# A change to a kernel

A Trainium2 kernel in Tile for eight cores. Each change is traced through the code before it is run; then its result is given, and at the end why.

## The inputs

From the reference program:

~~~python
kernel_name = 'mk_adj_resnorm_d4_adj_r2_e2d566'
~~~

The reference program's inputs, by name, type and shape, before any split over the cores:

~~~text
x: bfloat16 [4096, 128]
adj: bfloat16 [4096, 4096]
L0_gnn_W_in: bfloat16 [128, 128]
L0_gnn_W_out: bfloat16 [128, 128]
L1_gnn_t: bfloat16 [1]
L1_gnn_alpha: bfloat16 [1]
L1_gnn_W: bfloat16 [128, 128]
L1_gnn_b: bfloat16 [128]
L2_gnn_W0: bfloat16 [3, 128, 128]
L2_gnn_b0: bfloat16 [128]
L2_gnn_W1: bfloat16 [3, 128, 128]
L2_gnn_b1: bfloat16 [128]
L3_gnn_beta1: bfloat16 [1]
L3_gnn_beta2: bfloat16 [1]
~~~

## The kernel

This version passes the check below.

~~~python
import heapq
from concourse import mybir
import concourse.bass as bass
from concourse.masks import make_identity
F32 = mybir.dt.float32
BF = mybir.dt.bfloat16
OP = mybir.AluOpType
ACT = mybir.ActivationFunctionType
AX = mybir.AxisListType
NC = 8
N = 4096
R = N // NC
H = 128
NT = R // 128
EPS = 1e-5
SHIFT = 20.0
BETA_MAX = 18.0
PIECE = 0.53
LAND = {2: 1.8, 3: 2.6}
def input_shard_spec():
    return {"adj": (("core_a", "core_b", "hbm"), None)}
def kernel(tc, ins, outs):
    nc = tc.nc
    with tc.sbuf_pool(name="persist", bufs=1) as sb, tc.sbuf_pool(name="work", bufs=4) as wk, \
            tc.psum_pool(name="psum", bufs=1) as ps:
        _body(tc, nc, ins, outs, sb, wk, ps)
class Line:
    def __init__(self):
        self.now, self.n, self.heap = 0.0, 0, []
    def add(self, gen, after=0.0):
        self.n += 1
        heapq.heappush(self.heap, (self.now + after, self.n, gen))
    def run(self):
        while self.heap:
            self.now, _, gen = heapq.heappop(self.heap)
            try:
                self.add(gen, next(gen))
            except StopIteration:
                pass
def _body(tc, nc, ins, outs, sb, wk, ps):
    ps2 = tc.psum_pool(name="psum_small", bufs=1)
    psq = ps2.__enter__()
    adj, x = ins["adj"], ins["x"]
    ve, ac, pe, gp = nc.vector, nc.scalar, nc.tensor, nc.gpsimd
    def acc(name, dt=F32, w=512):
        return ps.tile([128, w], dt, name=name, tag="acc", bufs=4)
    def pq_(name, dt=F32, w=512):
        return psq.tile([128, w], dt, name=name, tag="pq", bufs=3)
    def tp_(name, dt=BF, w=512):
        return psq.tile([128, w], dt, name=name, tag="tp", bufs=1)
    A = [sb.tile([128, NT, R], BF, name=f"A{c}") for c in range(NC)]
    AT = sb.tile([128, NT, NC, R], BF, name="AT")
    X0 = sb.tile([128, NC, NT, H], BF, name="X0")
    xo = sb.tile([128, NT, H], BF, name="xo")
    ident = sb.tile([128, 128], BF, name="ident")
    make_identity(nc, ident[:])
    for c in range(NC):
        if c == 1:
            pid = nc.sync.partition_id()
            nc.sync.dma_start(out=xo[:], in_=x[bass.ds(pid * R, R), :].rearrange("(p t) f -> p t f", t=NT))
        if c == 0:
            for u in range(0, NT, 2):
                nc.sync.dma_start(out=A[0][:, u:u + 2, :],
                                  in_=adj[:, 0:R].rearrange("(p t) j -> p t j", t=NT)[:, u:u + 2, :])
            continue
        if c == NC - 2:
            nc.sync.dma_start(out=X0[:], in_=x.rearrange("(c p t) f -> p c t f", c=NC, t=NT))
        nc.sync.dma_start(out=A[c][:],
                          in_=adj[:, c * R:(c + 1) * R].rearrange("(p t) j -> p t j", t=NT))
    def wload(name, ap):
        w = sb.tile([128, H], BF, name=name)
        nc.sync.dma_start(out=w[:], in_=ap)
        return w
    Win = wload("Win", ins["L0_gnn_W_in"][:, :])
    Wout = wload("Wout", ins["L0_gnn_W_out"][:, :])
    W1n = wload("W1n", ins["L1_gnn_W"][:, :])
    sc = sb.tile([128, 3], BF, name="sc")
    for i, nm in enumerate(["L1_gnn_alpha", "L3_gnn_beta1", "L3_gnn_beta2"]):
        nc.sync.dma_start(out=sc[:, i:i + 1], in_=ins[nm][:].unsqueeze(0).to_broadcast([128, 1]))
    b1bc = wload("b1bc", ins["L1_gnn_b"][:].unsqueeze(0).to_broadcast([128, H]))
    Wc = [[wload(f"Wc{l}{k}", ins[f"L2_gnn_W{l}"][k, :, :]) for k in range(3)] for l in range(2)]
    cb = []
    for l in range(2):
        t = sb.tile([1, H], BF, name=f"cb{l}")
        nc.sync.dma_start(out=t[:], in_=ins[f"L2_gnn_b{l}"][:].unsqueeze(0))
        cb.append(t)
    onesrow = sb.tile([1, 128], BF, name="onesrow")
    ve.memset(onesrow[:], 1.0)
    mhalf = sb.tile([128, 2], F32, name="mhalf")
    gp.memset(mhalf[:], -0.5)
    def gbuf(name):
        return [sb.tile([128, NC, 258], BF, name=f"{name}{q}") for q in range(NT)]
    ga, gb_, gc = (gbuf(n) for n in ("ga", "gb", "gc"))
    G1, G2, GT, GH, GT2 = ([g[:, :, 0:H] for g in l] for l in (ga, gb_, gc, ga, gb_))
    GA = [[g[:] for g in l] for l in (gc, ga)]
    FO = [g[:, :, 0:2 * H].rearrange("p c (t f) -> p c t f", t=2) for g in gb_[:2]]
    PA = sb.tile([128, NC, R + 8], BF, name="PA")
    RA = sb.tile([128, NC, R + 8], BF, name="RA")
    nsem = 1 + 4 * 8
    with tc.collective(replica_groups=[list(range(NC))],
                       shared_outs=[g[:] for g in ga + gb_ + gc + [RA]], sems=nsem) as cc:
        semi = iter(cc.sems)
        link = [cc, semi]
        line = Line()
        arrive = {}
        def send(dst, src, key=None):
            if key is not None:
                arrive[key] = line.now + LAND[len(key[0])]
            cc, semi = link
            s = next(semi)
            inc = cc.remote_dma_broadcast_einops(dst, src, remote_sem=s, repeat="R p f -> S p R f")
            cc.wait_inc(s, inc, acquire=[dst])
        rs = sb.tile([128, NT, NC], F32, name="rs")
        with tc.manual_schedule(engines={mybir.EngineType.PE, mybir.EngineType.DVE, mybir.EngineType.Activation}):
            warm = acc("warm")
            for _ in range(16):
                pe.matmul(warm[:, 0:128], lhsT=ident[:], rhs=ident[:], start=True, stop=True)
            yps = {}
            def l0_mm(it, c):
                if it not in yps:
                    yps[it] = acc(f"yp{it}")
                for q in range(NT):
                    pe.matmul(yps[it][:, 0:128], lhsT=X0[:, c, q, :], rhs=AT[:, q, c, it * 128:(it + 1) * 128],
                              start=(q, c) == (0, 0), stop=(q, c) == (NT - 1, NC - 1))
            for c in range(NC):
                if c == NC - 1:
                    for k in range(NC - 1):
                        l0_mm(0, k)
                pts = [(tp_ if t == 3 else pq_)(f"pt{c}_{t}", BF) for t in range(NT)]
                if c == 0:
                    for t in range(NT):
                        for it in range(2):
                            pe.transpose(pts[t][:, it * 128:(it + 1) * 128], A[c][:, it, t:R:NT], ident[:])
                for t in range(NT):
                    pt = pts[t]
                    for it in range(2 if c == 0 else 0, NT):
                        pe.transpose(pt[:, it * 128:(it + 1) * 128], A[c][:, it, t:R:NT], ident[:])
                    csl = PA[:, c, R + 2 * t:R + 2 * t + 2].bitcast(F32)
                    if t % 2:
                        ac.activation(AT[:, t, c, :], pt[:], ACT.Copy, accum_out=csl)
                    else:
                        ve.tensor_scalar(AT[:, t, c, :], pt[:], 1.0, None, op0=OP.mult, op1=OP.add, accum_out=csl)
                pp = acc(f"pp{c}")
                for it in range(NT):
                    pe.matmul(pp[:], lhsT=xo[:, it, :], rhs=A[c][:, it, :], start=it == 0, stop=it == NT - 1)
                ac.activation(PA[:, c, 0:R], pp[:], ACT.Copy)
                for t in range(NT):
                    junk = wk.tile([128, R], BF, name="junk", bufs=2)
                    ve.tensor_scalar(junk[:], A[c][:, t, :], 1.0, None, op0=OP.mult, op1=OP.add,
                                     accum_out=rs[:, t, c:c + 1])
        s = next(semi)
        inc = cc.remote_dma_broadcast_einops(RA[:], PA[:], remote_sem=s, rearrange="R p S f -> S p R f")
        cc.wait_inc(s, inc, acquire=[RA[:]])
        scf = sb.tile([128, 3], F32, name="scf")
        ve.tensor_copy(out=scf[:], in_=sc[:])
        alpha = scf[:, 0:1]
        om_alpha = sb.tile([128, 1], F32, name="om_alpha")
        ve.tensor_scalar(om_alpha[:], alpha, -1.0, 1.0, op0=OP.mult, op1=OP.add)
        deg = sb.tile([128, NT], F32, name="deg")
        ve.tensor_reduce(deg[:], rs[:], axis=AX.X, op=OP.add)
        def guarded_recip(dst, d, cmp, tag):
            z = wk.tile([128, NT], F32, name=f"z{tag}")
            ve.tensor_scalar(z[:], d, 0.0, None, op0=cmp)
            u = wk.tile([128, NT], F32, name=f"u{tag}")
            if cmp == OP.is_le:
                ve.scalar_tensor_tensor(u[:], d, 0.0, z[:], op0=OP.max, op1=OP.add)
            else:
                ve.tensor_tensor(u[:], d, z[:], op=OP.add)
            ve.reciprocal(dst, u[:])
            return z
        rrow = sb.tile([128, NT], F32, name="rrow")
        guarded_recip(rrow[:], deg[:], OP.is_le, "r")
        inv1 = sb.tile([128, NT], F32, name="inv1")
        od = sb.tile([128, NT], F32, name="od")
        ve.tensor_scalar(od[:], deg[:], alpha, om_alpha[:], op0=OP.mult, op1=OP.add)
        z1 = guarded_recip(inv1[:], od[:], OP.is_equal, "o")
        ve.tensor_scalar(z1[:], z1[:], -1.0, 1.0, op0=OP.mult, op1=OP.add)
        ve.tensor_tensor(inv1[:], inv1[:], z1[:], op=OP.mult)
        cdeg = sb.tile([128, NT], F32, name="cdeg")
        ve.tensor_reduce(cdeg[:], RA[:, :, R:R + 8].bitcast(F32).rearrange("p r t -> p t r"), axis=AX.X, op=OP.add)
        rcol = sb.tile([128, NT], F32, name="rcol")
        guarded_recip(rcol[:], cdeg[:], OP.is_le, "c")
        def ln_stats(v, mv):
            st = wk.tile([128, 6], F32, name="st")
            ve.bn_stats(st[:], v)
            yield 0.33
            ve.bn_aggr(mv, st[:])
            yield 0.2
        def layernorm(v, dst):
            mv = wk.tile([128, 2], F32, name="mv")
            yield from ln_stats(v, mv[:])
            va = wk.tile([128, 1], F32, name="va")
            ve.tensor_scalar(va[:], mv[:, 1:2], EPS, None, op0=OP.add)
            yield 0.2
            rstd = wk.tile([128, 1], F32, name="rstd")
            gp.tensor_tensor(rstd[:], va[:], mhalf[:, 0:1], op=OP.pow)
            yield 0.7
            ve.tensor_scalar(dst, v, mv[:, 0:1], rstd[:], op0=OP.subtract, op1=OP.mult)
            yield 0.3
        def transposed(dst, src, scale=None, bank=None):
            p = tp_("tp", BF, 128)[:, 0:128] if bank is None else bank[:, 256:320].bitcast(BF)
            pe.transpose(p, src, ident[:])
            if scale is None:
                ac.activation(dst, p, ACT.Copy)
            else:
                ac.activation(dst, p, ACT.Copy, scale=scale)
        X1 = sb.tile([128, NT, H], BF, name="X1")
        X1T = sb.tile([128, NT, 128], BF, name="X1T")
        W1T = sb.tile([128, H], BF, name="W1T")
        def l0_main():
            for it in range(NT):
                for c in range(NC - 1 if it == 0 else 0, NC):
                    l0_mm(it, c)
                    yield PIECE / 2
                line.add(l0_tail(it, yps[it]), 0.15)
            yield from main()
        def l0_tail(it, yp):
            yT = wk.tile([128, 128], BF, name="yT")
            ac.activation(yT[:], yp[:, 0:128], ACT.Copy)
            yield 0.5
            p1 = pq_("p1")
            pe.matmul(p1[:, 0:128], lhsT=yT[:], rhs=Win[:], start=True, stop=True)
            yield 0.3
            v = wk.tile([128, H], F32, name="v0")
            ve.scalar_tensor_tensor(v[:], p1[:, 0:128], rrow[:, it:it + 1], xo[:, it, :], op0=OP.mult, op1=OP.add)
            while line.now < 4.0:
                yield 0.2
            p2 = pq_("p2")
            for r in range(NC):
                pe.matmul(p2[:, 0:128], lhsT=RA[:, r, it:R:NT], rhs=Wout[:], start=r == 0, stop=r == NC - 1)
            yield 0.7
            v2 = wk.tile([128, H], F32, name="v2")
            ve.scalar_tensor_tensor(v2[:], p2[:, 0:128], rcol[:, it:it + 1], v[:], op0=OP.mult, op1=OP.add)
            yield 0.3
            yield from layernorm(v2[:], X1[:, it, :])
            send(G1[it], X1[:, it, :], ("G1", it))
            transposed(X1T[:, it, :], X1[:, it, :], om_alpha[:])
        transposed(W1T[:], W1n[:])
        def prod(G, key, tag, feat_major, emit, pre=None):
            p = [acc(f"{tag}{it}") for it in range(NT)]
            todo = {it: list(range(NT)) for it in range(NT)}
            pq = {}
            while todo:
                pick = [(it, q) for it in todo for q in todo[it] if line.now >= arrive.get((key, q), 1e9)]
                if not pick:
                    yield 0.05
                    continue
                it, q = pick[0]
                first, last = len(todo[it]) == NT, len(todo[it]) == 1
                todo[it].remove(q)
                if last and pre:
                    pq[it] = pq_("pq")[:, 0:128]
                    pre(it, pq[it])
                for c in range(NC):
                    a = AT[:, q, c, it * 128:(it + 1) * 128]
                    g = G[q][:, c, :]
                    pe.matmul(p[it][:, 0:128], lhsT=g if feat_major else a, rhs=a if feat_major else g,
                              start=first and c == 0, stop=last and c == NC - 1)
                    if c % 4 == 3:
                        yield PIECE / 2
                if last:
                    del todo[it]
                    line.add(emit(it, p[it], pq.get(it)), 0.18)
        X2 = sb.tile([128, NT, H], BF, name="X2")
        X2T = sb.tile([128, NT, 128], BF, name="X2T")
        def pre1(it, pq):
            pe.matmul(pq, lhsT=X1T[:, it, :], rhs=W1T[:], start=True, stop=False)
        def emit1(it, p, pq):
            y = wk.tile([128, 128], BF, name="y1")
            ve.tensor_scalar(y[:], p[:, 0:128], alpha, None, op0=OP.mult)
            yield 0.33
            pe.matmul(pq, lhsT=y[:], rhs=W1T[:], start=False, stop=True)
            yield 0.26
            v = wk.tile([128, H], F32, name="v0")
            ve.scalar_tensor_tensor(v[:], pq, inv1[:, it:it + 1], b1bc[:], op0=OP.mult, op1=OP.add)
            yield 0.33
            v2 = wk.tile([128, H], F32, name="v2")
            ve.scalar_tensor_tensor(v2[:], v[:], 0.0, X1[:, it, :], op0=OP.max, op1=OP.add)
            yield 0.33
            yield from layernorm(v2[:], X2[:, it, :])
            send(G2[it], X2[:, it, :], ("G2", it))
            yield 0.2
            transposed(X2T[:, it, :], X2[:, it, :])
        Hh = sb.tile([128, NT, H], BF, name="Hh")
        HhT = sb.tile([128, NT, 128], BF, name="HhT")
        def cheb(l, Gin, kin, Gt, kt, xT, tail):
            T1 = sb.tile([128, NT, H], BF, name=f"T1_{l}")
            T1T = sb.tile([128, NT, 128], BF, name=f"T1T_{l}")
            def emit_a(it, p, _):
                ve.tensor_copy(out=T1[:, it, :], in_=p[:, 0:128])
                yield 0.25
                send(Gt[it], T1[:, it, :], (kt, it))
                yield 0.2
                transposed(T1T[:, it, :], T1[:, it, :])
            def pre_b(it, pq):
                pe.matmul(pq, lhsT=onesrow[:], rhs=cb[l][:], start=True, stop=False)
                pe.matmul(pq, lhsT=xT[:, it, :], rhs=Wc[l][0][:], start=False, stop=False)
                pe.matmul(pq, lhsT=T1T[:, it, :], rhs=Wc[l][1][:], start=False, stop=False)
            def emit_b(it, p, pq):
                t2 = wk.tile([128, 128], BF, name="t2")
                ve.scalar_tensor_tensor(t2[:], p[:, 0:128], 2.0, xT[:, it, :], op0=OP.mult, op1=OP.subtract)
                yield 0.33
                pe.matmul(pq, lhsT=t2[:], rhs=Wc[l][2][:], start=False, stop=True)
                yield 0.26
                m = wk.tile([128, H], F32, name="em")
                ac.activation(m[:], pq, ACT.Relu, scale=-1.0)
                yield 0.3
                e = wk.tile([128, H], F32, name="ee")
                ac.activation(e[:], m[:], ACT.Exp, scale=-1.0)
                yield 0.01
                yield from tail(it, pq, e, p)
            yield from prod(Gin, kin, f"ca{l}_", False, emit_a)
            yield from prod(Gt, kt, f"cb{l}_", True, emit_b, pre_b)
        def tail_h(it, pq, e, p):
            r = wk.tile([128, H], F32, name="er")
            ve.tensor_scalar(r[:], pq, 0.0, -1.0, op0=OP.max, op1=OP.add)
            yield 0.41
            ve.tensor_tensor(Hh[:, it, :], e[:], r[:], op=OP.add)
            yield 0.25
            send(GH[it], Hh[:, it, :], ("GH", it))
            yield 0.2
            transposed(HhT[:, it, :], Hh[:, it, :])
        XN = [sb.tile([128, NT, 258], BF, name=f"XN{l}") for l in range(2)]
        XB = [sb.tile([128, NT, 128], BF, name=f"XB{l}") for l in range(2)]
        epsrow = sb.tile([128, 2], F32, name="epsrow")
        gp.memset(epsrow[:, 0:1], 0.0)
        gp.memset(epsrow[:, 1:2], EPS)
        bh = sb.tile([128, 1], F32, name="bh")
        ve.tensor_scalar(bh[:], scf[:, 1:2], float(H) ** -0.5, None, op0=OP.mult)
        for l in range(2):
            gp.memset(XN[l][:, :, 256:258], 1.0)
        mine = {}
        def attn_send(l, it, xn, bank):
            p = bank[:, 256:320].bitcast(BF)
            pe.transpose(p, xn, ident[:])
            yield 0.25
            ac.activation(XN[l][:, it, 0:128], p, ACT.Copy, scale=float(H) ** -0.5 if l == 0 else 1.0)
            yield 0.3
            send(GA[l][it], XN[l][:, it, :], (f"GA{l}", it))
            if l == 0:
                ac.activation(XB[l][:, it, :], p, ACT.Copy, scale=bh[:])
            else:
                ve.tensor_scalar(XB[l][:, it, :], XN[l][:, it, 0:128], scf[:, 2:3], None, op0=OP.mult)
            mine[l, it] = line.now + 0.3
        def tail_x3(it, pq, e, p):
            r = wk.tile([128, H], F32, name="er")
            ve.scalar_tensor_tensor(r[:], pq, 0.0, X2[:, it, :], op0=OP.max, op1=OP.add)
            yield 0.41
            v = wk.tile([128, H], F32, name="v2")
            ve.tensor_tensor(v[:], r[:], e[:], op=OP.add)
            yield 0.33
            mv = wk.tile([128, 2], F32, name="mv")
            yield from ln_stats(v[:], mv[:])
            ab = wk.tile([128, 2], F32, name="ab")
            ve.scalar_tensor_tensor(ab[:], mv[:, 1:2].to_broadcast([128, 2]), 1e-24 * EPS / H, epsrow[:],
                                    op0=OP.max, op1=OP.add)
            yield 0.2
            rs2 = wk.tile([128, 2], F32, name="rs2")
            gp.tensor_tensor(rs2[:], ab[:], mhalf[:], op=OP.pow)
            yield 0.85
            xn = wk.tile([128, H], BF, name="xn")
            ve.tensor_scalar(xn[:], v[:], mv[:, 0:1], rs2[:, 0:1], op0=OP.subtract, op1=OP.mult)
            nb = wk.tile([128, 1], F32, name="nb")
            ve.tensor_scalar(nb[:], mv[:, 0:1], rs2[:, 1:2], -1.0, op0=OP.mult, op1=OP.mult)
            yield 0.25
            ac.activation(XN[0][:, it, 128:256], v[:], ACT.Identity, bias=nb[:], scale=rs2[:, 1:2])
            yield 0.05
            yield from attn_send(0, it, xn[:], p)
        def masks():
            for g in range(NC):
                q, c = g // 2, 4 * (g % 2)
                for u in range(0, 4, 2):
                    ve.tensor_scalar(A[g][:, u:u + 2, :], AT[:, q, c + u:c + u + 2, :], 0.0, 1e-30,
                                     op0=OP.is_gt, op1=OP.max)
                    yield 1.1
        def main():
            yield from prod(G1, "G1", "a1_", True, emit1, pre1)
            line.add(masks(), 2.0)
            yield from cheb(0, G2, "G2", GT, "T1", X2T, tail_h)
            yield from cheb(1, GH, "GH", GT2, "T2", HhT, tail_x3)
            yield from attn((tail_a, tail_b))
        X4 = sb.tile([128, NT, H], BF, name="X4")
        scores = {}
        def score_bank():
            if not scores:
                ps2.__exit__(None, None, None)
                scores["ctx"] = tc.psum_pool(name="psum_scores", bufs=1, reuse_waits="tile")
                scores["pool"] = scores["ctx"].__enter__()
            return scores["pool"]
        def attn(tails):
            po, Ps, done = {}, {}, {}
            groups = [(0, h, g) for h in range(2) for g in range(NC)]
            groups += [(1, 0, g) for g in range(4)] + [(1, 1, 0), (1, 1, 1)] + [(1, 0, g) for g in range(4, 8)]
            groups += [(1, 1, g) for g in range(2, 8)]
            act_free = 0.0
            def score(n):
                l, h, g = groups[n]
                q, c = g // 2, 4 * (g % 2)
                s_ = score_bank().tile([128, 4, 256], F32, name="s", tag="s", bufs=2)
                for k in range(4):
                    pe.matmul(s_[:, k, :], lhsT=GA[l][q][:, c + k, 0:128], rhs=XB[l][:, 2 * h:2 * h + 2, :],
                              start=True, stop=True)
                return s_
            def soft(n, s_):
                l, h, g = groups[n]
                e = wk.tile([128, 4, 256], BF, name="e", bufs=3)
                P = wk.tile([128, 4, 256], BF, name="P", bufs=4)
                parts = 2 if n >= len(groups) - 2 else 1
                for u in range(parts):
                    k = slice(4 // parts * u, 4 // parts * (u + 1))
                    ac.activation(e[:, k, :], s_[:, k, :], ACT.Exp, bias=-SHIFT)
                    yield 1.05 / parts
                    if u == 0 and parts == 2:
                        continue
                    for w in range(parts):
                        k = slice(4 // parts * w, 4 // parts * (w + 1))
                        ve.tensor_tensor(P[:, k, :], e[:, k, :], A[g][:, k, 256 * h:256 * (h + 1)], op=OP.min)
                yield 0.65 / parts
                Ps[n] = P
            def pv(n):
                l, h, g = groups[n]
                q, c = g // 2, 4 * (g % 2)
                if g == 0:
                    po[l, h] = [acc(f"po{l}_{2 * h + u}") for u in range(2)]
                for u in range(2):
                    for k in range(4):
                        pe.matmul(po[l, h][u][:, 0:129], lhsT=Ps[n][:, k, 128 * u:128 * (u + 1)],
                                  rhs=GA[l][q][:, c + k, 128:257], start=g == 0 and k == 0, stop=g == 7 and k == 3)
            def may_score(n):
                l, h, g = groups[n]
                need = [mine.get((l, 2 * h + u), 1e9) for u in range(2)] + [arrive.get((f"GA{l}", g // 2), 1e9)]
                return line.now >= max(need + [done.get(n - 2, 0.0)])
            ns = nv = 0
            while nv < len(groups):
                if ns < len(groups) and ns - nv < 4 and may_score(ns):
                    s_ = score(ns)
                    begin = max(act_free, line.now + 0.7)
                    act_free = begin + 1.02
                    done[ns] = act_free
                    line.add(soft(ns, s_), begin - line.now)
                    ns += 1
                    yield PIECE
                elif nv in Ps:
                    pv(nv)
                    l, h, g = groups[nv]
                    nv += 1
                    yield PIECE
                    if g == NC - 1:
                        for u in range(2):
                            line.add(finish(l, 2 * h + u, po[l, h][u], tails[l]), 0.15 + 0.1 * u)
                else:
                    yield 0.05
        def finish(l, it, p, tail):
            rz = wk.tile([128, 1], F32, name="rz")
            ve.reciprocal(rz[:], p[:, 128:129])
            yield 0.2
            yield from tail(it, p, rz[:])
        def tail_a(it, p, rz):
            dst = XN[1][:, it, 128:256]
            y = wk.tile([128, H], F32, name="ya")
            ve.tensor_scalar(y[:], p[:, 0:128], rz, None, op0=OP.mult)
            yield 0.39
            ve.scalar_tensor_tensor(dst, y[:], 0.3, y[:], op0=OP.mult, op1=OP.max)
            yield 0.3
            sq = wk.tile([128, H], F32, name="sq")
            ss = wk.tile([128, 1], F32, name="ss")
            ac.activation(sq[:], dst, ACT.Square, accum_out=ss[:])
            yield 0.5
            ve.tensor_scalar(ss[:], ss[:], 1e-24, None, op0=OP.max)
            yield 0.2
            rn = wk.tile([128, 1], F32, name="rn")
            gp.tensor_tensor(rn[:], ss[:], mhalf[:, 0:1], op=OP.pow)
            yield 0.7
            xn = wk.tile([128, H], BF, name="xn")
            ve.tensor_scalar(xn[:], dst, rn[:], None, op0=OP.mult)
            yield 0.25
            yield from attn_send(1, it, xn[:], p)
        def tail_b(it, p, rz):
            h = wk.tile([128, H], F32, name="v0")
            y = wk.tile([128, H], F32, name="ya")
            if it == 3:
                ac.activation(y[:], p[:, 0:128], ACT.Copy, scale=rz)
            else:
                ve.tensor_scalar(y[:], p[:, 0:128], rz, None, op0=OP.mult)
            yield 0.25
            ve.scalar_tensor_tensor(h[:], y[:], 0.3, y[:], op0=OP.mult, op1=OP.max)
            yield 0.25
            v2 = wk.tile([128, H], F32, name="v2")
            ve.tensor_tensor(v2[:], h[:], XN[0][:, it, 128:256], op=OP.add)
            yield 0.25
            yield from layernorm(v2[:], X4[:, it, :])
            h, u = divmod(it, 2)
            send(FO[h][:, :, u, :], X4[:, it, :])
            if u == 1:
                nc.sync.dma_start(
                    out=outs[0].rearrange("(c p t) f -> p c t f", c=NC, t=NT)[:, :, 2 * h:2 * h + 2, :], in_=FO[h])
        E = mybir.EngineType
        with tc.manual_schedule(engines={E.PE, E.DVE, E.Activation, E.Pool}):
            line.add(l0_main())
            line.run()
        pss, ps3 = scores["pool"], scores["ctx"]
        big = sb.tile([1, 2], F32, name="big")
        ve.tensor_scalar(big[:], scf[0:1, 1:3], -1.0, None, op0=OP.mult)
        ve.tensor_tensor(big[:], big[:], scf[0:1, 1:3], op=OP.max)
        ve.tensor_tensor(big[:, 0:1], big[:, 0:1], big[:, 1:2], op=OP.max)
        flag = sb.tile([1, 1], mybir.dt.int32, name="flag")
        ve.tensor_scalar(flag[:], big[:, 0:1], BETA_MAX, None, op0=OP.is_gt)
    def row_max_attn(l, tail):
        S = AT[:, 0:2].rearrange("p q c i -> p (q c i)").bitcast(F32)
        P = X0[:].rearrange("p c t f -> p (c t f)")
        for it in range(NT):
            for g in range(NC):
                q, c = g // 2, 4 * (g % 2)
                s_ = acc("rs")
                pe.matmul(s_[:], lhsT=XN[l][:, it, 0:128], rhs=GA[l][q][:, c:c + 4, 0:128], start=True, stop=True)
                mt = pss.tile([128, 4, 128], BF, name="mt", tag="s", bufs=2)
                for k in range(4):
                    pe.transpose(mt[:, k, :], A[g][:, k, it * 128:(it + 1) * 128], ident[:])
                sg = S[:, g * R:(g + 1) * R]
                m = wk.tile([128, R], F32, name="P", bufs=4)
                ve.tensor_scalar(m[:], mt[:].rearrange("p k i -> p (k i)"), 0.5, None, op0=OP.is_gt)
                ve.scalar_tensor_tensor(sg, s_[:], scf[:, 1 + l:2 + l], m[:], op0=OP.mult, op1=OP.mult)
                ve.tensor_scalar(m[:], m[:], 1e9, -1e9, op0=OP.mult, op1=OP.add)
                ve.tensor_tensor(sg, sg, m[:], op=OP.add)
            nmx = wk.tile([128, 1], F32, name="ss")
            ve.tensor_reduce(nmx[:], S, axis=AX.X, op=OP.max)
            ve.tensor_scalar(nmx[:], nmx[:], -1.0, None, op0=OP.mult)
            ac.activation(P, S, ACT.Exp, bias=nmx[:])
            po = acc("rpo")
            for g in range(NC):
                q, c = g // 2, 4 * (g % 2)
                pt = pss.tile([128, R], BF, name="rpt", tag="s", bufs=2)
                for k in range(4):
                    j = g * R + k * 128
                    pe.transpose(pt[:, k * 128:(k + 1) * 128], P[:, j:j + 128], ident[:])
                ve.tensor_copy(out=PA[:, g, 0:R], in_=pt[:])
                for k in range(4):
                    pe.matmul(po[:, 0:129], lhsT=PA[:, g, k * 128:(k + 1) * 128], rhs=GA[l][q][:, c + k, 128:257],
                              start=g == 0 and k == 0, stop=g == 7 and k == 3)
            rz = wk.tile([128, 1], F32, name="rz")
            ve.reciprocal(rz[:], po[:, 128:129])
            for _ in tail(it, po, rz[:]):
                pass
    redo = nc.values_load(flag[0:1, 0:1], min_val=0, max_val=1)
    with tc.If(redo > 0):
        with tc.collective(replica_groups=[list(range(NC))], shared_outs=[g[:] for g in ga + gb_[:2]], sems=8) as cc2:
            link[:] = [cc2, iter(cc2.sems)]
            row_max_attn(0, tail_a)
            row_max_attn(1, tail_b)
    ps3.__exit__(None, None, None)
~~~

## The check

Each version is built for the chip and then run in the instruction-level simulator with its race detector on. The run must end, and the outputs must be finite and agree with the reference within bounds. A version can fail by a data race, a semaphore race, a deadlock, NaN or inf, wrong values, a read of memory that it has not written, or a refusal by the build. The simulator fills memory that was never written with NaN and refuses most reads of bytes that still belong to an earlier tile. Tile gives a tile its slot at its first write; tiles of one tag take their slots in the order in which the code first writes them, while other ready work may be reordered; a deadlock over slots is found when the kernel is built. The race detector takes semaphore waits and drains, with what follows from them, as order. Queue order serves between TensorE's matmuls and transposes, except in the row-tile case below; on another engine it does not order a compute instruction's write after an earlier compute instruction's read, whatever the distance. It also counts as data races, when nothing orders them, two engines on one PSUM bank and 32-partition quadrant, reads included; two matmuls from different row tiles of one tiling mode into one bank and quadrant; and two Pool instructions in which different Q7 cores both read or both write the same 16 partitions, the cores being counted from each operand's start partition. A wait on an engine's compute instruction covers its earlier compute instructions. Most reads of SBUF or PSUM bytes last written under another tensor's name are refused, padding included.

## Change 1, to the kernel above

~~~diff
--- before.py
+++ after.py
@@ -54,19 +54,22 @@
     xo = sb.tile([128, NT, H], BF, name="xo")
     ident = sb.tile([128, 128], BF, name="ident")
     make_identity(nc, ident[:])
+    identf = sb.tile([128, 128], F32, name="identf")
+    nc.vector.tensor_copy(out=identf[:], in_=ident[:])
+    def load_x(c, n):
+        nc.sync.dma_start(out=X0[:, c:c + n], in_=x.rearrange("(c p t) f -> p c t f", c=NC, t=NT)[:, c:c + n])
     for c in range(NC):
-        if c == 1:
+        rows = adj[:, c * R:(c + 1) * R].rearrange("(p t) j -> p t j", t=NT)
+        if c == 0:
+            for u in range(NT):
+                nc.sync.dma_start(out=A[0][:, u, :], in_=rows[:, u, :])
             pid = nc.sync.partition_id()
             nc.sync.dma_start(out=xo[:], in_=x[bass.ds(pid * R, R), :].rearrange("(p t) f -> p t f", t=NT))
-        if c == 0:
-            for u in range(0, NT, 2):
-                nc.sync.dma_start(out=A[0][:, u:u + 2, :],
-                                  in_=adj[:, 0:R].rearrange("(p t) j -> p t j", t=NT)[:, u:u + 2, :])
-            continue
-        if c == NC - 2:
-            nc.sync.dma_start(out=X0[:], in_=x.rearrange("(c p t) f -> p c t f", c=NC, t=NT))
-        nc.sync.dma_start(out=A[c][:],
-                          in_=adj[:, c * R:(c + 1) * R].rearrange("(p t) j -> p t j", t=NT))
+        else:
+            nc.sync.dma_start(out=A[c][:], in_=rows)
+        if c < 4:
+            load_x(c, 1)
+    load_x(4, 4)
     def wload(name, ap):
         w = sb.tile([128, H], BF, name=name)
         nc.sync.dma_start(out=w[:], in_=ap)
@@ -123,26 +126,27 @@
                     pe.matmul(yps[it][:, 0:128], lhsT=X0[:, c, q, :], rhs=AT[:, q, c, it * 128:(it + 1) * 128],
                               start=(q, c) == (0, 0), stop=(q, c) == (NT - 1, NC - 1))
             for c in range(NC):
-                if c == NC - 1:
-                    for k in range(NC - 1):
-                        l0_mm(0, k)
-                pts = [(tp_ if t == 3 else pq_)(f"pt{c}_{t}", BF) for t in range(NT)]
-                if c == 0:
-                    for t in range(NT):
-                        for it in range(2):
-                            pe.transpose(pts[t][:, it * 128:(it + 1) * 128], A[c][:, it, t:R:NT], ident[:])
-                for t in range(NT):
-                    pt = pts[t]
-                    for it in range(2 if c == 0 else 0, NT):
-                        pe.transpose(pt[:, it * 128:(it + 1) * 128], A[c][:, it, t:R:NT], ident[:])
-                    csl = PA[:, c, R + 2 * t:R + 2 * t + 2].bitcast(F32)
-                    if t % 2:
-                        ac.activation(AT[:, t, c, :], pt[:], ACT.Copy, accum_out=csl)
-                    else:
-                        ve.tensor_scalar(AT[:, t, c, :], pt[:], 1.0, None, op0=OP.mult, op1=OP.add, accum_out=csl)
-                pp = acc(f"pp{c}")
+                A32 = A[c][:].rearrange("p t j -> p (t j)").bitcast(F32).rearrange("p (t u) -> p t u", t=NT)
+                pts = [pq_(f"pt{c}_{u}") for u in range(2)]
+                for it in range(NT):
+                    for u in range(2):
+                        pe.transpose(pts[u][:, it * 128:(it + 1) * 128], A32[:, it, u:R // 2:2], identf[:])
+                for u in range(2):
+                    pairs = pts[u][:].bitcast(BF).rearrange("p (i two) -> p i two", two=2)
+                    for v in range(2):
+                        t = 2 * u + v
+                        csl = PA[:, c, R + 2 * t:R + 2 * t + 2].bitcast(F32)
+                        if u:
+                            ac.activation(AT[:, t, c, :], pairs[:, :, v], ACT.Copy, accum_out=csl)
+                        else:
+                            ve.tensor_scalar(AT[:, t, c, :], pairs[:, :, v], 1.0, None, op0=OP.mult, op1=OP.add,
+                                             accum_out=csl)
+                pp = tp_(f"pp{c}", F32)
                 for it in range(NT):
                     pe.matmul(pp[:], lhsT=xo[:, it, :], rhs=A[c][:, it, :], start=it == 0, stop=it == NT - 1)
+                if 1 <= c <= 4:
+                    for it in range(NT):
+                        l0_mm(it, c - 1)
                 ac.activation(PA[:, c, 0:R], pp[:], ACT.Copy)
                 for t in range(NT):
                     junk = wk.tile([128, R], BF, name="junk", bufs=2)
@@ -209,7 +213,7 @@
         W1T = sb.tile([128, H], BF, name="W1T")
         def l0_main():
             for it in range(NT):
-                for c in range(NC - 1 if it == 0 else 0, NC):
+                for c in range(4, NC):
                     l0_mm(it, c)
                     yield PIECE / 2
                 line.add(l0_tail(it, yps[it]), 0.15)
@@ -218,19 +222,19 @@
             yT = wk.tile([128, 128], BF, name="yT")
             ac.activation(yT[:], yp[:, 0:128], ACT.Copy)
             yield 0.5
-            p1 = pq_("p1")
-            pe.matmul(p1[:, 0:128], lhsT=yT[:], rhs=Win[:], start=True, stop=True)
+            p1 = yp[:, 128:256]
+            pe.matmul(p1, lhsT=yT[:], rhs=Win[:], start=True, stop=True)
             yield 0.3
             v = wk.tile([128, H], F32, name="v0")
-            ve.scalar_tensor_tensor(v[:], p1[:, 0:128], rrow[:, it:it + 1], xo[:, it, :], op0=OP.mult, op1=OP.add)
-            while line.now < 4.0:
+            ve.scalar_tensor_tensor(v[:], p1, rrow[:, it:it + 1], xo[:, it, :], op0=OP.mult, op1=OP.add)
+            while line.now < 4.6:
                 yield 0.2
-            p2 = pq_("p2")
+            p2 = yp[:, 256:384]
             for r in range(NC):
-                pe.matmul(p2[:, 0:128], lhsT=RA[:, r, it:R:NT], rhs=Wout[:], start=r == 0, stop=r == NC - 1)
+                pe.matmul(p2, lhsT=RA[:, r, it:R:NT], rhs=Wout[:], start=r == 0, stop=r == NC - 1)
             yield 0.7
             v2 = wk.tile([128, H], F32, name="v2")
-            ve.scalar_tensor_tensor(v2[:], p2[:, 0:128], rcol[:, it:it + 1], v[:], op0=OP.mult, op1=OP.add)
+            ve.scalar_tensor_tensor(v2[:], p2, rcol[:, it:it + 1], v[:], op0=OP.mult, op1=OP.add)
             yield 0.3
             yield from layernorm(v2[:], X1[:, it, :])
             send(G1[it], X1[:, it, :], ("G1", it))
~~~

### Trace

1. The hunks, in order.
 - Loads: adds `identf` (F32 [128,128], VectorE copy of `ident`). `A[0]` loads as four `rows[:, u, :]` DMAs, `xo` follows them, and `X0` splits into `load_x(c, 1)` for c=0..3 plus `load_x(4, 4)`.
 - Transpose loop: two fp32 tiles per c in tag `pq` replace four bf16 tiles in `pq`/`tp`. `pp` moves from `acc` to `tp`, and `l0_mm(it, c - 1)` runs for c=1..4.
 - `l0_main`: c runs from 4 to 7 for every `it`.
 - `l0_tail`: `p1` and `p2` become columns 128:256 and 256:384 of `yp`; the time threshold goes from 4.0 to 4.6.

2. Loads. `load_x(c, n)` covers c=0,1,2,3 and then 4..7, so all eight slices are written once. Both sides have shape [128, n, 4, 128]. `A[0][:, u, :]` for u=0..3 covers all of `A[0]`. `xo` is still loaded before `pp` reads it, and Tile derives the wait from the tile access. `identf` is written by `nc.vector.tensor_copy(out=identf[:], in_=ident[:])` before any transpose. It adds 512 bytes per partition. A rough sum of the persistent and work tiles is about 199,000 bytes against about 212,800, so the growth is harmless.

3. Do the fp32 transposes pick the right columns? `A32` is [128, 4, 256]; word w holds bf16 columns 2w and 2w+1. `A32[:, it, u:R // 2:2]` takes w = u+2i, i=0..127, so the columns are 2u+4i and 2u+4i+1. With `t = 2 * u + v`, half v is column t+4i, which is exactly the old `t:R:NT`. First trip u=0, v=0: columns 0,4,8,...; last u=1, v=1: 3,7,...,511. `pairs` is [128, 512, 2], and `pairs[:, :, v]` at index it*128+i is the old `pt` order. The mapping is the same.

4. Are these operands legal? Input, identity and output are all fp32, so the output keeps the input dtype; the Trainium skill's PSUM page says transposes write the input dtype uncast. Each tile is 512×4 = 2048 bytes, one bank. The bf16 read at v=1 starts 2 bytes past a word; the PSUM page allows reads at a multiple of the element size. Writes go to SBUF. `accum_out` lands at `PA` offset (c*520+512+2t)*2 bytes, a multiple of 4, as before.

5. Can a pair viewed as fp32 lose bits? A pair (0, 1.0) is 0x3F800000 or 0x00003F80 depending on the half, the second being subnormal. Finite bf16 numbers in the high half give no fp32 NaN or inf. An uncast move keeps the pattern; flushing subnormals would drop the even column of such a pair. The Trainium skill does not say that a transpose flushes; "uncast" points to pass-through. This stays a residual risk for values, with no printed line establishing a failure.

6. The reads of c=0, VectorE's and ScalarE's, need only c=0 transposes, already earlier on the PE queue. `pts[0]` is read only by VectorE and `pts[1]` only by ScalarE, so no two readers share a bank.

7. Slot of `tp` (1). `pp{c}` is F32 512 wide, one bank. `pp1` waits for ScalarE's copy of `pp0`, which follows ScalarE's two `AT` copies of c=0, all fed by earlier PE work. After `pp7`, the `W1T` transpose takes the slot once the `pp7` copy is done. No cycle. Banks: 4+3+1 = 8, unchanged.

8. Slots of `acc` (4). `warm` takes one, `yp0`, `yp1` and `yp2` take three, and `yp3` needs the slot of `warm`. `warm` has only its own 16 matmuls as accessors, all earlier on PE, so it is released. No `pp` now competes for these slots.

9. Accumulation into `yp`. At c=1, `l0_mm(it, 0)` issues (q,c)=(0,0) with start; c=2,3,4 add slices 1,2,3; `l0_main` adds 4..7 and stops at (3,7). Each slice occurs once. `AT[:, q, c - 1]` was written in the previous trip. Each `yp` is alone in its bank, so the starts of `pp` and transposes do not clear its bits while it is open.

10. `p1` in the bank of `yp`. `p1`'s start clears the bank's bits but not its data, and the `yp` group has stopped. PE needs `yT`, which ScalarE writes after reading `yp[:, 0:128]`; the data dependency orders that read before `p1`.

11. `p2` against VectorE's read of `p1`. Question: does anything order the eight `p2` matmuls after `v` has read `p1`? No data links them, and the columns are disjoint (128:256 and 256:384), so by address alone there is no dependency, while a bank collision would count as a race. Both are slices of one tile, and Tile serializes any same-bank pair of two engines within a tensor; `v` is issued before `p2`. The wait follows from that, and the earlier `p1` group had `stop=True`. `rrow` and `rcol` are ready before. The pair is closed.

12. Do longer `yp` lifetimes starve `prod(G1)`? `l0_main` spends 1.06 per `it`, so tails begin at 1.21, 2.27, 3.33 and 4.39. They reach `p2` at about 4.61, 4.67, 4.73 and 5.19, and read `p2` 0.7 later, at most 5.89. Sends come at about 7.3 to 7.9, and G1 arrives 1.8 later, from about 9.1. Thus every `yp` reader precedes the first `a1_` matmul in program order, and slots free without a cycle.

13. Work tags with four tails close together: `yT`, `v0`, `v2`, `st`, `mv`, `va`, `rstd` each have 4 buffers for 4 tails. In `prod(G1)`, it=0 takes q=0..3 from 9.14 in steps of 0.53 (q=3's arrival, 9.7, precedes its turn at 10.7). Each later `it` follows 2.12 apart, while `emit1` reads `pq` within about 0.8. Three `pq` slots suffice for four users.

14. Semaphores: 1 for RA plus 8 groups of 4 sends, against `nsem = 1 + 4 * 8`. No send was added or removed, and RA's `wait_inc` still has `acquire=[RA[:]]`.

15. Weighing: no certain fault was found. The riskiest access is `p2` written beside VectorE's read of `p1` in one bank, closed by both being slices of the single `yp` tile. Next is the bit preservation of subnormal pairs in the fp32 transpose, supported by "uncast". The forecast is that the version should pass, with wrong values as the likeliest alternative.

Verdict before the run: it passes the check (chance of passing: 81 in 100).

### Result

The version passed the check.

## Why change 1 passed

A near version deadlocked:

~~~text
concourse.bass_interp.DeadlockException: Deadlock detected!
Tile p1_676 (needed by I-677, InstMatmult from kernel.py::226) is waiting for a slot of tag 'pq' of pool 'psum_small' (bufs=3); all of that tag's slots are held by p2_649, p2_658, p2_667.
If the tiles on a line above must be live at the same time, raise bufs= for their tag or give some of them another tag.
Core 0, ins I-679, InstTensorScalarPtr from kernel.py::229 deadlocked waiting for instruction I-677, InstMatmult from kernel.py::226 to complete in instruction I-679
Core 0, ins I-681, InstMatmult from kernel.py::234 deadlocked waiting for instruction I-677, InstMatmult from kernel.py::226 to start in instruction I-681
[cut]
~~~

From that version to this one:

~~~diff
--- before.py
+++ after.py
@@ -223,17 +223,17 @@
             ac.activation(yT[:], yp[:, 0:128], ACT.Copy)
             yield 0.5
-            p1 = pq_("p1")
-            pe.matmul(p1[:, 0:128], lhsT=yT[:], rhs=Win[:], start=True, stop=True)
+            p1 = yp[:, 128:256]
+            pe.matmul(p1, lhsT=yT[:], rhs=Win[:], start=True, stop=True)
             yield 0.3
             v = wk.tile([128, H], F32, name="v0")
-            ve.scalar_tensor_tensor(v[:], p1[:, 0:128], rrow[:, it:it + 1], xo[:, it, :], op0=OP.mult, op1=OP.add)
+            ve.scalar_tensor_tensor(v[:], p1, rrow[:, it:it + 1], xo[:, it, :], op0=OP.mult, op1=OP.add)
             while line.now < 4.6:
                 yield 0.2
-            p2 = pq_("p2")
+            p2 = yp[:, 256:384]
             for r in range(NC):
-                pe.matmul(p2[:, 0:128], lhsT=RA[:, r, it:R:NT], rhs=Wout[:], start=r == 0, stop=r == NC - 1)
+                pe.matmul(p2, lhsT=RA[:, r, it:R:NT], rhs=Wout[:], start=r == 0, stop=r == NC - 1)
             yield 0.7
             v2 = wk.tile([128, H], F32, name="v2")
-            ve.scalar_tensor_tensor(v2[:], p2[:, 0:128], rcol[:, it:it + 1], v[:], op0=OP.mult, op1=OP.add)
+            ve.scalar_tensor_tensor(v2[:], p2, rcol[:, it:it + 1], v[:], op0=OP.mult, op1=OP.add)
             yield 0.3
             yield from layernorm(v2[:], X1[:, it, :])
~~~

The weakest place is PSUM slots, because `while line.now < 4.6` makes tails 0 to 2 of `l0_tail` hold back their second product and then write it almost together. `p1 = yp[:, 128:256]` and `p2 = yp[:, 256:384]` keep it right: both live in the `yp` bank the tail already owns, so no new slot is needed. Four `yp` tiles fit the four `acc` slots, and the `a1_` tiles are first written only after all tails have read theirs.

The near version used `pq_("p1")` and `pq_("p2")`, with three slots. From the code's yields, tails 0, 1 and 2 write `p2` at 4.61, 4.67 and 4.73, matching the holders p2_649, p2_658 and p2_667. Tail 3 needs `p1` (p1_676) at 4.89. The first slot frees only when VectorE runs `v2` of tail 0, traced at 5.31. Tail 3's `v`, I-679, is traced at 5.19, so it stands ahead on VectorE, and waits for I-677, which waits for the slot. That closes the cycle; I-681 is likely tail 3's `p2`.

The deciding rules are the message's (a tile waits until its tag has a free slot) and the code's: `manual_schedule` covers PE and VectorE, so their order is the traced one.

The trace in hindsight. The forecast was right. Step 12 decided it: its times recount to 4.61, 4.67, 4.73 and 5.19 for `p2`, 5.89 for the last read, and 9.14 for the first G1 arrival. With step 8's four `acc` slots, these show that the `yp` tiles cannot starve. The trace never says why `p1` and `p2` had to leave `pq`, although the same times show it: three `p2` tiles held while tail 3 asks for `p1`. Step 11's doubt about `p2` beside the read of `p1` is settled by the clean run under the race detector. Step 5's doubt about uncast pairs is settled for the simulator only; the chip was not run. Step 2's space sum is only rough, and the build accepted it.

To carry over. When a change moves the time at which generators in a hand-ordered schedule take PSUM tiles, list by traced time which tiles of each tag are held and whether the read that frees one is queued behind an instruction that needs the next slot.
